# A change to a kernel

A Trainium2 kernel in raw Bass. Each change is traced through the code before it is run; then its result is given, and at the end why.

## The inputs

From the reference program:

~~~python
kernel_name = 'mk_decoder_postln_d1_seqx_r8_cc8c5e'
~~~

The reference program's inputs, by name, type and shape:

~~~text
x: float32 [32, 64, 256]
ctx_2048: float32 [32, 64, 256]
L0_attn_w_project: float32 [768, 256]
L0_attn_w_out: float32 [256, 256]
L0_xattn_Wq: float32 [64, 64]
L0_xattn_bq: float32 [64]
L0_xattn_Wk: float32 [64, 64]
L0_xattn_bk: float32 [64]
L0_xattn_Wv: float32 [64, 64]
L0_xattn_bv: float32 [64]
L0_xattn_Wo: float32 [64, 64]
L0_xattn_bo: float32 [64]
L0_ffn_w1: float32 [1024, 256]
L0_ffn_b1: float32 [1024]
L0_ffn_ln_g: float32 [1024]
L0_ffn_ln_b: float32 [1024]
L0_ffn_w2: float32 [256, 1024]
L0_ffn_b2: float32 [256]
~~~

## The kernel

This version passes the check below. Parts that the changes do not touch are left out, as marked.

~~~python
import itertools
from contextlib import ExitStack
import numpy as np
import concourse.bass as bass
from concourse import mybir
ALU = mybir.AluOpType
ACT = mybir.ActivationFunctionType
AXL = mybir.AxisListType
F32 = mybir.dt.float32
BF16 = mybir.dt.bfloat16
F16 = mybir.dt.float16
P = 128
D = 256
NPAIR = 16
SEQ = 64
SH, SD = 16, 16
XH, XC = 8, 8
INNER = 1024
EPS = 1e-5
MASK = -4.0e9
ROUND = 12582912.0
ROUND16, OFF16 = ROUND + 0x6600, 1536.0
PART_SLOT = {"q": (0, 1, 2), "k": (1, 2, 0)}
HALF, HH = 64, XH // 2
ROW_M = 6 * XC
K_MAX, K_EXP = ROW_M, ROW_M + 2
XW = ("qA", "qB", "kA", "kB", "v", "o")
XBIAS = ("qA", "qB", "kA", "kB", "v", "o")
ROTATED = XBIAS[0:4]
AHEAD = 14
class Pair:
    def __init__(self, turn, off):
        self.turn, self.off = turn, off
        self.v = 2 * turn + off
        self.p = off % 2
        self.uses = turn + off // 2
        self.ring, self.rounds = off % 3, off // 3
        self.slot, self.laps = off % 4, off // 4
    def plus(self, n):
        return Pair(self.turn, self.off + n)
class Event:
    def __init__(self, sem, steps):
        self.sem, self.steps = sem, steps
    def at(self, pair, step):
        return self.steps * pair.v + step
def build_layer(nc, x, xT, ctx, wpT, woT, xW, xB, rows, w1T, w2T, attn_tables, rotary_tables, out):
    with ExitStack() as outer:
        es = outer
        def sb(name, shape, dt=F32):
            return es.enter_context(nc.sbuf_tensor(name, shape, dt))
        def bank(name, dt=F32):
            return es.enter_context(nc.psum_tensor(name, [P, 2048 // (4 if dt == F32 else 2)], dt))
        def sem(name):
            return es.enter_context(nc.semaphore(name))
        def event(name, steps=1):
            return Event(sem(name), steps)
# ... lines 57 to 75 left out
        XALL = sb("XALL", [P, NPAIR, D])
# ... lines 77 to 85 left out
        US = sb("US", [P, 2, D])
        RD = sb("RD", [P, 32])
        AN = sb("AN", [P, 2, 2, SEQ])
        AT = sb("AT", [P, D])
        Y2, st2, mv2, rs2 = sb("Y2", [P, D]), sb("st2", [P, 6]), sb("mv2", [P, 2]), sb("rs2", [P, 3])
        sqs = sb("sqs", [P, D])
        g_b = [bank(f"g_b{n}") for n in range(2)]
        ln1 = event("ln1", 7)
        u_sb, ut_ps, u_nrm = event("u_sb"), event("ut_ps"), event("u_nrm", 2)
        at_ps, at_sb, xo_ps = event("at_ps"), event("at_sb"), event("xo_ps")
# ... lines 96 to 98 left out
        GROUPS = (slice(0, NPAIR - 2), slice(NPAIR - 2, NPAIR - 1), slice(NPAIR - 1, NPAIR))
        phase_a = outer.enter_context(ExitStack())
        es = phase_a
        X = sb("X", [P, 2, D])
        XT = sb("XT", [P, 2, 2, P])
        C = sb("C", [P, 4, D])
        QK = sb("QK", [P, 4, P])
        KM = sb("KM", [P, 2, 4, P])
        VS = sb("VS", [P, D])
        VM = sb("VM", [P, 2, D])
        smax = sb("smax", [P, SH])
        SP = sb("SP", [P, SH, SEQ])
        ssum, srec = sb("ssum", [P, SH]), sb("srec", [P, SH])
        PT = sb("PT", [P, 8, P])
        AO = sb("AO", [P, 2, P])
# ... lines 114 to 117 left out
        QA = sb("QA", [P, 6, HH, D], BF16)
        KA = sb("KA", [P, 6, HH, D], BF16)
        VA = sb("VA", [P, 2, 2, 2, XH, 32])
        MX = sb("MX", [P, 2, 2, HH, 2])
        MR = sb("MR", [64, P], BF16)
        PB = sb("PB", [P, 4, 2, D])
# ... lines 124 to 128 left out
        ld_w, ld_rows = [sem(f"ld_w{n}") for n in range(8)], sem("ld_rows")
        s_init, s_pad, s_tab = sem("s_init"), [sem(f"s_pad{r}") for r in range(3)], sem("s_tab")
        NCROSS = 16 * 4
        s_ones, s_late = sem("s_ones"), sem("s_late")
        NINIT, NLATE = 3, 5
# ... lines 134 to 144 left out
        ro_sb = {n: event(n + "_rot", 2) for n in "qk"}
        split = {n: event(n + "_split", 5) for n in "qk"}
        xv_ps, xv_sb = event("xv_ps"), event("xv_sb")
        expand = {n: [sem(f"expand_{n}{p}") for p in range(3)] for n in "qk"}
        stored = {n: [sem(f"stored_{n}{p}") for p in range(2)] for n in "qk"}
        parts_hbm = {n: [nc.dram_tensor(f"parts_{n}{p}", (4, P, D), BF16, kind="Internal").ap() for p in range(2)] for n in "qk"}
# ... lines 151 to 156 left out
        WEIGHTS = [((w1f, w1q, k // 4, k % 4), (w2f, w2q, k // 4, k % 4))[k // 4] for k in range(8)]
        W_SUM, W_TOTAL, W_ROUND = 2, 6, 7
        ROWS_PIECE = (D + 3 * INNER) // 4
        NEXPAND, NSTORE = 16 * 4, 16 * 2
        NMROW = 16 * 2
        block = es.enter_context(nc.Block())
        def wait(eng, ev, pair, step):
            eng.wait_ge(ev.sem, ev.at(pair, step))
        def carry_wait():
            nc.vector.tensor_copy(unused[:], half[:])
        def real(pair):
            return 0 <= pair.v < NPAIR
        def fresh(pair):
            return real(pair) and pair.v > 2
        def has(pair, back):
            return not isinstance(pair.v, int) or pair.v >= back
        def tile_at(i, n):
            return i.plus(n // 16), n % 16
        def u_transpose(pe, i, ps):
            wait(pe, u_sb, i, 1)
            for u in range(2):
                for b in range(2):
                    q = 2 * u + b
                    last = nc.tensor.transpose(ps[:, P * q:P * q + P], US[:, b, P * u:P * u + P], ident)
            last.then_inc(ut_ps.sem, 1)
        def att_transpose(pe, i, ps):
            wait(pe, u_nrm, i, 2)
            for u in range(2):
                last = nc.tensor.transpose(ps[:, P * u:P * u + P], AN[:, u].rearrange("p b c -> p (b c)"), ident)
            last.then_inc(at_ps.sem, 1)
        def x_out_proj(pe, i, ps):
            wait(pe, at_sb, i, 1)
            nc.tensor.matmul(ps[:, 0:D], xw["o"], AT[:, :], start=True, stop=True).then_inc(xo_ps.sem, 1)
        def at_copy(act, i, g):
            wait(act, at_ps, i, 1)
            if has(i, 1):
                wait(act, xo_ps, i.plus(-1), 1)
            nc.scalar.activation(AT[:, :], g_b[g][:, 0:D], ACT.Identity, bias=xb["v"]).then_inc(at_sb.sem, 1)
        def square_sum(act, i):
            wait(act, ln2, i, 7)
            if has(i, 1):
                act.wait_ge(s_sq, i.v)
            nc.scalar.activation(sqs[:].unsqueeze(1), XALL[:, bass.ds(i.v, 1), :], ACT.Square,
                                 accum_out=sumsq[:, bass.ds(i.v, 1)]).then_inc(s_sq, 1)
# ... lines 201 to 210 left out
        def norm2_stats(dve, i, g):
            wait(dve, xo_ps, i, 1)
            if has(i, 1):
                wait(dve, ln2, i.plus(-1), 7)
            wait(dve, ln1, i, 7)
            nc.vector.scalar_tensor_tensor(out=Y2[:].unsqueeze(1), in0=g_b[g][:, 0:D].unsqueeze(1), scalar=xb["o"],
                                           in1=XALL[:, bass.ds(i.v, 1), :], op0=ALU.add, op1=ALU.add).then_inc(ln2.sem, 1)
            wait(dve, ln2, i, 1)
            nc.vector.bn_stats(st2[:], Y2[:]).then_inc(ln2.sem, 1)
            wait(dve, ln2, i, 2)
            nc.vector.bn_aggr(mv2[:], st2[:]).then_inc(ln2.sem, 1)
        def norm2(act, i):
            wait(act, ln2, i, 6)
            nc.scalar.activation(XALL[:, i.v, :], Y2[:], ACT.Identity, bias=rs2[:, 2:3], scale=rs2[:, 1:2]).then_inc(ln2.sem, 1)
        def norm2_max(dve, i):
            wait(dve, ln2, i, 7)
            nc.vector.tensor_reduce(amax[:, bass.ds(i.v, 1)], XALL[:, bass.ds(i.v, 1), :], AXL.X, ALU.max,
                                    apply_absolute_value=True).then_inc(s_amax, 1)
        def rstd(pool, ev, i, mv, rs):
            wait(pool, ev, i, 3)
            nc.gpsimd.tensor_tensor(rs[:, 0:1], mv[:, 1:2], epsc[:], ALU.add).then_inc(ev.sem, 1)
            wait(pool, ev, i, 4)
            nc.gpsimd.tensor_tensor(rs[:, 1:2], rs[:, 0:1], half[:], ALU.pow).then_inc(ev.sem, 1)
            wait(pool, ev, i, 5)
            nc.gpsimd.tensor_scalar(rs[:, 2:3], mv[:, 0:1], rs[:, 1:2], -1.0, ALU.mult, ALU.mult).then_inc(ev.sem, 1)
        def mean_square(dve, n):
            c = GROUPS[n]
            dve.wait_ge(s_sq, c.stop)
            nc.vector.tensor_scalar(sumsq[:, c], sumsq[:, c], 1.0 / D, EPS, ALU.mult, ALU.add).then_inc(s_pow, 1)
        def mean_power(pool, n):
            c = GROUPS[n]
            pool.wait_ge(s_pow, 2 * n + 1)
            nc.gpsimd.tensor_tensor(rms[:, c], sumsq[:, c], halves[:, c], ALU.pow).then_inc(s_pow, 1)
        def factors(dve, n):
            def link(ins, step):
                ins.then_inc(s_st, 1)
                dve.wait_ge(s_st, 5 * n + step)
            c = GROUPS[n]
            dve.wait_ge(s_pow, 2 * n + 2)
            link(nc.vector.tensor_tensor(ceil1[:, c], amax[:, c], rms[:, c], ALU.mult), 1)
            link(nc.vector.tensor_scalar(ceil1[:, c], ceil1[:, c], 1e-5, None, ALU.max), 2)
            link(nc.vector.reciprocal(inv1[:, c], ceil1[:, c]), 3)
            link(nc.vector.scalar_tensor_tensor(out=mul1[:, c], in0=inv1[:, c], scalar=127.0, in1=rms[:, c],
                                                op0=ALU.mult, op1=ALU.mult), 4)
            link(nc.vector.tensor_scalar(deq1[:, c], ceil1[:, c], wmean[:, 0:1], 1.0 / 127.0, ALU.mult, ALU.mult), 5)
        def bodies(eng, body):
            for k in range(NPAIR):
                body(Pair(0, k))
        @block.sync
        def _(sp):
            def load_x(a):
                if has(a, 2):
                    wait(sp, ln1, a.plus(-2), 1)
                sp.dma_start(X[:, a.p, :], x[bass.ds(a.v, 1)].rearrange("o p d -> (o p) d")).then_inc(ld_x[a.p], 16)
            def load_xT(a):
                if has(a, 2):
                    wait(sp, qk_ps, a.plus(-2), 1)
                    wait(sp, vs_ps, a.plus(-2), 1)
                sp.dma_start(XT[:, a.p], xT[bass.ds(a.v, 1)].rearrange("o p k t -> (o p) k t")).then_inc(ld_xT[a.p], 16)
            def load_c(j):
                if has(j, 4):
                    wait(sp, xv_ps, j.plus(-4), 1)
                    wait(sp, ro_ps["k"], j.plus(-4), 1)
                sp.dma_start(C[:, j.slot, :], ctx[bass.ds(j.v, 1)].rearrange("o p d -> (o p) d")).then_inc(ld_c[j.slot], 16)
            def store_parts(n, j):
                if has(j, 2):
                    sp.wait_ge(expand[n][j.plus(-2).ring], NEXPAND * (j.plus(-2).rounds + 1))
                wait(sp, split[n], j, 5)
                dst = parts_hbm[n][j.p].rearrange("t r x -> r t x")
                for slots, parts in (((0, 2), (0, 2)), ((2, 4), (1, 3))) if n == "q" else (((0, 3), (0, 3)), ((3, 4), (1, 2))):
                    sp.dma_start(dst[:, slice(*slots)], part[n][:, slice(*parts)]).then_inc(stored[n][j.p], 16)
            def expand_rows(n, j):
                if has(j, 3):
                    wait(sp, e_ps, j.plus(-3), 16)
                elif n == "k":
                    sp.wait_ge(s_pad[j.ring], 2)
                sp.wait_ge(stored[n][j.p], NSTORE * (j.uses + 1))
                dst = {"q": QA, "k": KA}[n]
                for e in range(2):
                    src = parts_hbm[n][j.p].rearrange("t (e c w) x -> e c t (w x)", e=2, c=XC)[e]
                    first = src[:, 0:1].broadcast_to([XC, 3, 2 * HH * D]) if n == "q" else src[:, 0:3]
                    for g, group in enumerate((first, src[:, 1:4])):
                        low = HALF * e + 3 * XC * g
                        sp.dma_start(dst[low:low + 3 * XC, 2 * j.ring:2 * j.ring + 2].rearrange("p b h x -> p (b h x)"),
                                     group).then_inc(expand[n][j.ring], 16)
            def cross_values(a):
                if has(a, 1):
                    wait(sp, ao_ps, a.plus(-1), 1)
                wait(sp, vs_sb, a, 1)
                for b in range(2):
                    src, dst = slice(SEQ * b, SEQ * b + SEQ), slice(SEQ - SEQ * b, 2 * SEQ - SEQ * b)
                    sp.dma_start(VM[dst, b].rearrange("p (j e f) -> p j e f", e=2, f=SD)[:, :, 1 - b],
                                 VS[src, :].rearrange("p (j e f) -> p j e f", e=2, f=SD)[:, :, 1 - b]).then_inc(crossed, 16)
            def load_weights(n):
                w, q, k, c = WEIGHTS[n]
                if k == 0:
                    part_w = w1T[P * (c // 2):P * (c // 2) + P, 512 * (c % 2):512 * (c % 2) + 512]
                    sp.dma_start(w[:, 512 * c:512 * c + 512], part_w).then_inc(ld_w[n], 16)
                else:
                    part_w = w2T.rearrange("(k p) n -> p k n", p=P)[:, 2 * c:2 * c + 2]
                    sp.dma_start(w[:, 512 * c:512 * c + 512].rearrange("p (k n) -> p k n", k=2), part_w).then_inc(ld_w[n], 16)
            def load_rows(n):
                cols = slice(ROWS_PIECE * n, ROWS_PIECE * (n + 1))
                sp.dma_start(row_tab[:, cols], rows.rearrange("(a n) -> a n", a=1)[:, cols].broadcast_to([P, ROWS_PIECE])).then_inc(ld_rows, 16)
            def max_rows(i, b):
                wait(sp, mt_sb, i, 2 * b + 2)
                for m in range(2):
                    sp.dma_start(QA[ROW_M + m:ROW_M + m + HALF + 1:HALF, 2 * i.ring + b].rearrange("e h (u t) -> e (h u) t", u=2),
                                 MR[32 * m:32 * m + 16, :]).then_inc(mrow[i.ring][b], 16)
            p0, p1, p2, p3 = (Pair(0, a) for a in range(4))
            wpk = wpT.rearrange("(k p) n -> p k n", p=P)
            sp.dma_start(wp[:, :, 0:2 * D], wpk[:, :, 0:2 * D]).then_inc(ld_wp, 16)
            sp.dma_start(wp[:, :, 2 * D:3 * D], wpk[:, :, 2 * D:3 * D]).then_inc(ld_wv, 16)
            load_c(p0)
            sp.dma_start(xw_all[:], xW).then_inc(ld_cross, 16)
            sp.dma_start(xb_all[:], xB).then_inc(ld_cross, 16)
            sp.dma_start(rot_tab[:], rotary_tables).then_inc(ld_cross, 16)
            load_xT(p1)
            load_x(p0)
            sp.dma_start(wout[:], woT.rearrange("(k p) n -> p k n", p=P)).then_inc(ld_cross, 16)
            load_c(p1)
            load_x(p1)
            load_c(p2)
            load_c(p3)
            def prologue():
                cross_values(p0)
                load_xT(p2)
                store_parts("k", p0)
                expand_rows("k", p0)
                cross_values(p1)
                load_x(p2)
                store_parts("q", p0)
                expand_rows("q", p0)
                load_xT(p3)
                store_parts("k", p1)
                expand_rows("k", p1)
                cross_values(p2)
                store_parts("q", p1)
                max_rows(p0, 0)
                expand_rows("q", p1)
                load_x(p3)
                store_parts("k", p2)
                load_xT(Pair(0, 4))
                expand_rows("k", p2)
            def body(i):
                nxt, j, a = i.plus(1), i.plus(2), i.plus(3)
                if i.v >= 1 and real(a):
                    load_c(a)
                if real(i):
                    max_rows(i, 1)
                if real(a):
                    cross_values(a)
                if real(j):
                    store_parts("q", j)
                if real(nxt):
                    max_rows(nxt, 0)
                if real(j):
                    expand_rows("q", j)
                if real(i.plus(4)):
                    load_x(i.plus(4))
                if real(a):
                    store_parts("k", a)
                if real(i.plus(5)):
                    load_xT(i.plus(5))
                if W_SUM <= i.v + 1 < W_SUM + 4:
                    for n in range(2 * (i.v + 1 - W_SUM), 2 * (i.v + 1 - W_SUM) + 2):
                        load_weights(n)
                if W_TOTAL <= i.v < W_TOTAL + 4:
                    load_rows(i.v - W_TOTAL)
                if real(a):
                    expand_rows("k", a)
            prologue()
            bodies(sp, body)
        @block.tensor
        def _(pe):
            last_read = {}
            def use(bank, ev, pair, step):
                if bank.name in last_read:
                    pe.wait_ge(*last_read[bank.name])
                last_read[bank.name] = (ev.sem, ev.at(pair, step))
                return bank
            def qk_proj(a, bank):
                pe.wait_ge(ld_xT[a.p], 16 * (a.uses + 1))
                ps = use(bank, qk_sb, a, 1)
                for c in range(4):
                    for k in range(2):
                        last = nc.tensor.matmul(ps[:, P * c:P * c + P], wp[:, k, P * c:P * c + P],
                                                XT[:, a.p, k, :], start=k == 0, stop=k == 1)
                last.then_inc(qk_ps.sem, 1)
            def v_proj(a, bank):
                pe.wait_ge(ld_xT[a.p], 16 * (a.uses + 1))
                ps = use(bank, vs_sb, a, 3)
                for k in range(2):
                    last = nc.tensor.matmul(ps[:, 0:D], XT[:, a.p, k, :], wp[:, k, 2 * D:3 * D], start=k == 0, stop=k == 1)
                last.then_inc(vs_ps.sem, 1)
            def scores(a):
                banks = [use(g_b[r], sc_sub, a, 4 - r) for r in range(2)]
                for r in range(2):
                    rows = slice(HALF * r, HALF * r + HALF)
                    nc.tensor.matmul(banks[r][:, :], identb[rows, :], maskb[rows].rearrange("p h s -> p (h s)"),
                                     start=True, stop=False, skip_group_check=True)
                for c in range(2):
                    wait(pe, km[c], a, 1)
                    for r in range(2):
                        for b in range(2):
                            last = nc.tensor.matmul(g_b[r][SEQ * b:SEQ * b + SEQ, D * c:D * c + D],
                                                    QK[HALF * r:HALF * r + HALF, c, SEQ * b:SEQ * b + SEQ],
                                                    KM[HALF * r:HALF * r + HALF, c, :, SEQ * b:SEQ * b + SEQ],
                                                    start=False, stop=True, skip_group_check=True)
                last.then_inc(sc_ps.sem, 1)
            def transpose_p(a):
                wait(pe, s_norm, a, 1)
                for g in range(2):
                    ps = use(g_b[2 - g], pt_sb, a, g + 1)
                    for j in range(4):
                        h = 2 * (4 * g + j)
                        last = nc.tensor.transpose(ps[:, P * j:P * j + P],
                                                   SP[:, h:h + 2, :].rearrange("p h s -> p (h s)"), ident)
                    last.then_inc(pt_ps.sem, 1)
            def self_pv(a):
                ps = use(g_b[2], ao_sb, a, 1)
                wait(pe, pt_sb, a, 2)
                wait(pe, vs_sb, a, 3)
                pe.wait_ge(crossed, 32 * (a.v + 1))
                for j in range(8):
                    for b in range(2):
                        col = P * (j // 4) + SEQ * b
                        last = nc.tensor.matmul(ps[32 * (j % 4):32 * (j % 4) + 32, col:col + SEQ],
                                                VM[:, b, 32 * j:32 * j + 32], PT[:, j, SEQ * b:SEQ * b + SEQ],
                                                start=True, stop=True)
                last.then_inc(ao_ps.sem, 1)
            def out_proj(a):
                ps = use(g_b[1], ln1, a, 1)
                wait(pe, ao_sb, a, 1)
                for c in range(2):
                    last = nc.tensor.matmul(ps[:, 0:D], AO[:, c, :], wout[:, c, :], start=c == 0, stop=c == 1)
                last.then_inc(op_ps.sem, 1)
            def rotary_proj(n, bank, j):
                pe.wait_ge(ld_cross, NCROSS)
                if n == "q":
                    wait(pe, ln1, j, 7)
                    src = XALL[:, j.v, :]
                else:
                    pe.wait_ge(ld_c[j.slot], 16 * (j.laps + 1))
                    src = C[:, j.slot, :]
                ps = use(bank, ro_sb[n], j, 2)
                nc.tensor.matmul(ps[:, 0:D], xw[n + "A"], src, start=True, stop=True)
                nc.tensor.matmul(ps[:, D:2 * D], xw[n + "B"], src, start=True, stop=True).then_inc(ro_ps[n].sem, 1)
            def xv_proj(v):
                pe.wait_ge(ld_c[v.slot], 16 * (v.laps + 1))
                ps = use(g_b[1], xv_sb, v, 1)
                for s in range(2):
                    last = nc.tensor.matmul(ps[:, P * s:P * s + P], C[:, v.slot, P * s:P * s + P], xw["v"],
                                            start=True, stop=True)
                last.then_inc(xv_ps.sem, 1)
            def max_ready(i, n):
                if n == 0:
                    pe.wait_ge(expand["q"][i.ring], NEXPAND * (i.rounds + 1))
                    pe.wait_ge(expand["k"][i.ring], NEXPAND * (i.rounds + 1))
                if has(i, 1) or n >= 2:
                    pe.wait_ge(mx_red.sem, 16 * i.v + n - 1)
# ... lines 472 to 479 left out
            def max_tile(i, n):
                max_ready(i, n)
                max_head(i, n, 0)
                max_head(i, n, 1)
            def max_transpose(i, b, g):
                ps = use(g_b[g], mt_sb, i, 2 * b + 2)
                wait(pe, mx_red, i, 8 * b + 8)
                nc.tensor.matmul(ps[0:16, 0:P], MX[:, b].rearrange("p e h u -> p (e h u)"), ident,
                                 start=True, stop=True).then_inc(mt_ps.sem, 1)
            def exp_ready(i, n):
                b = n // 8
                if n % 8 == 0:
                    pe.wait_ge(mrow[i.ring][b], NMROW * (i.rounds + 1))
                if has(i, 1) or n >= 2:
                    pe.wait_ge(e_sb.sem, 16 * i.v + n - 1)
# ... lines 495 to 516 left out
            def pv_step(v, m):
                late = int(v >= NPAIR - 2)
                return 16 * v + 2 * m + 2 + late
            def weight_total(g):
                use(g_b[g], Event(s_wq, 0), Pair(0, 0), 1)
                pe.wait_ge(s_wabs, 8)
                pe.wait_ge(s_late, NLATE)
                nc.tensor.matmul(g_b[g][:, 0:8], ones[:], wsum[:].rearrange("p k c -> p (k c)"), start=True, stop=True).then_inc(s_wtot, 1)
# ... lines 525 to 623 left out
        def _(act):
            def qk_copy(a, bank):
                wait(act, qk_ps, a, 1)
                if has(a, 1):
                    wait(act, sc_ps, a.plus(-1), 1)
                    for c in range(2):
                        wait(act, km[c], a.plus(-1), 1)
                nc.scalar.activation(QK[:].rearrange("p c t -> p (c t)"), bank[:, :], ACT.Copy).then_inc(qk_sb.sem, 1)
# ... lines 632 to 642 left out
            def self_exp(a, r):
                wait(act, sc_sub, a, 4 - r)
                part_r = SP[:].rearrange("p (c r k) s -> p c r (k s)", c=2, r=2)[:, :, r]
                nc.scalar.activation(part_r, part_r, ACT.Exp, scale=SD ** -0.5).then_inc(s_exp.sem, 1)
            def pt_copy(a):
                for g in range(2):
                    wait(act, pt_ps, a, g + 1)
                    if has(a, 1):
                        wait(act, ao_ps, a.plus(-1), 1)
                    nc.scalar.activation(PT[:, 4 * g:4 * g + 4, :].rearrange("p j t -> p (j t)"),
                                         g_b[2 - g][:, :], ACT.Copy).then_inc(pt_sb.sem, 1)
            def ao_copy(a):
                wait(act, ao_ps, a, 1)
                if has(a, 1):
                    wait(act, op_ps, a.plus(-1), 1)
                nc.scalar.activation(AO[:].rearrange("p c t -> p (c t)"), g_b[2][:, 0:D], ACT.Copy).then_inc(ao_sb.sem, 1)
            def mt_copy(i, b, g):
                wait(act, mt_ps, i, b + 1)
                before = i.plus(b - 1)
                if b == 1 or has(i, 1):
                    act.wait_ge(mrow[before.ring][1 - b], NMROW * (before.rounds + 1))
                nc.scalar.activation(MR[0:16, :], g_b[g][0:16, 0:P], ACT.Copy, scale=-1.0).then_inc(mt_sb.sem, 1)
            def exp_tile(i, n):
                wait(act, e_ps, i, n + 1)
                if has(i, 1) or n >= 4:
                    act.wait_ge(pv.sem, 8 * i.v + n // 2 - 1)
                nc.scalar.activation(PB[:, n % 4].rearrange("p e t -> p (e t)"), e_b[n % 2][:, :], ACT.Exp,
                                     scale=XC ** -0.5).then_inc(e_sb.sem, 1)
            def u_copy(i):
                wait(act, pv, i, 8)
                if has(i, 1):
                    wait(act, ut_ps, i.plus(-1), 1)
                nc.scalar.activation(US[:].rearrange("p s t -> p (s t)"), u_b[:, :], ACT.Copy).then_inc(u_sb.sem, 1)
            def norm1(a):
                wait(act, ln1, a, 6)
                nc.scalar.activation(XALL[:, a.v, :], Y1[:], ACT.Identity, bias=rs1[:, 2:3], scale=rs1[:, 1:2]).then_inc(ln1.sem, 1)
            def xv_copy(v):
                wait(act, xv_ps, v, 1)
# ... lines 681 to 686 left out
            def weight_sum(n):
                w, q, k, c = WEIGHTS[n]
                act.wait_ge(ld_w[n], 16)
                nc.scalar.activation(q[:].rearrange("p k n -> p (k n)")[:, 512 * c:512 * c + 512], w[:, 512 * c:512 * c + 512],
                                     ACT.Abs, accum_out=wsum[:, k, c:c + 1]).then_inc(s_wabs, 1)
            def weight_round(n):
                w, q, k, c = WEIGHTS[n]
                act.wait_ge(s_wq, 3)
                act.wait_ge(s_late, NLATE)
                nc.scalar.activation(w[:, 512 * c:512 * c + 512], w[:, 512 * c:512 * c + 512], ACT.Identity, bias=rnd[:],
                                     scale=winv[:, k:k + 1]).then_inc(s_wround, 1)
# ... lines 698 to 766 left out
        def k_mask(eng, ops, a, c, ev):
            wait(eng, qk_sb, a, 1)
            if has(a, 1):
                wait(eng, sc_ps, a.plus(-1), 1)
            ops.tensor_tensor(KM[:, c], QK[:, 2 + c, :].unsqueeze(1).broadcast_to([P, 4, P]),
                      kmask.unsqueeze(2).broadcast_to([P, 4, P]), ALU.mult).then_inc(ev[c].sem, 1)
        def ones_rows(ops, r):
            for e in range(2):
                ops.memset(KA[HALF * e + 32:HALF * e + 64, 2 * r:2 * r + 2].rearrange("p a h t -> p (a h t)"),
                           1.0).then_inc(s_pad[r], 1)
        def self_norm(eng, ops, a):
            wait(eng, s_sum, a, 2)
            ops.tensor_tensor(SP[:], SP[:], srec[:].unsqueeze(2).broadcast_to([P, SH, SEQ]),
                              ALU.mult).then_inc(s_norm.sem, 1)
        def split_parts(eng, ops, n, j):
            ev = split[n]
            wait(eng, ro_sb[n], j, 2)
            a, b = rot[n][:, 0, :], rot[n][:, 1, :]
            ops.tensor_tensor(full[n][:], a, b, ALU.add).then_inc(ev.sem, 1)
            if has(j, 1):
                eng.wait_ge(stored[n][1 - j.p], NSTORE * (j.plus(-1).uses + 1))
            s0, s1, s2 = PART_SLOT[n]
            ops.tensor_tensor(part[n][:, s0, :], a, b, ALU.add).then_inc(ev.sem, 1)
            wait(eng, ev, j, 2)
            ops.tensor_tensor(part[n][:, s1, :], full[n][:], part[n][:, s0, :], ALU.subtract).then_inc(ev.sem, 1)
            wait(eng, ev, j, 3)
            ops.tensor_tensor(full[n][:], full[n][:], part[n][:, s0, :], ALU.subtract).then_inc(ev.sem, 1)
            wait(eng, ev, j, 4)
            ops.tensor_tensor(part[n][:, s2, :], full[n][:], part[n][:, s1, :], ALU.subtract).then_inc(ev.sem, 1)
        @block.vector
        def _(dve):
            def row_max(a, r):
                if r == 1:
                    wait(dve, sc_ps, a, 1)
                nc.vector.tensor_reduce(smax[:].rearrange("p (c r k) -> p c r k", c=2, r=2)[:, :, r],
                                        g_b[r][:, :].rearrange("p (c k s) -> p c k s", c=2, s=SEQ),
                                        AXL.X, ALU.max).then_inc(sc_sub.sem, 1)
            def minus_max(a, r):
                wait(dve, sc_sub, a, 2 - r)
                if r == 1 and has(a, 1):
                    wait(dve, pt_ps, a.plus(-1), 2)
                nc.vector.tensor_tensor(SP[:].rearrange("p (c r k) s -> p c r k s", c=2, r=2)[:, :, r],
                                        g_b[r][:, :].rearrange("p (c k s) -> p c k s", c=2, s=SEQ),
                                        smax[:].rearrange("p (c r k) -> p c r k", c=2, r=2)[:, :, r].unsqueeze(3)
                                        .broadcast_to([P, 2, 4, SEQ]), ALU.subtract).then_inc(sc_sub.sem, 1)
            def self_sum(a):
                wait(dve, s_exp, a, 2)
                if has(a, 1):
                    wait(dve, s_norm, a.plus(-1), 1)
                nc.vector.tensor_reduce(ssum[:], SP[:], AXL.X, ALU.add).then_inc(s_sum.sem, 1)
                wait(dve, s_sum, a, 1)
                nc.vector.reciprocal(srec[:], ssum[:]).then_inc(s_sum.sem, 1)
            def norm1_stats(a):
                wait(dve, op_ps, a, 1)
                dve.wait_ge(ld_x[a.p], 16 * (a.uses + 1))
                if has(a, 1):
                    wait(dve, ln1, a.plus(-1), 7)
                nc.vector.tensor_tensor(Y1[:], g_b[1][:, 0:D], X[:, a.p, :], ALU.add).then_inc(ln1.sem, 1)
                wait(dve, ln1, a, 1)
                nc.vector.bn_stats(st1[:], Y1[:]).then_inc(ln1.sem, 1)
                wait(dve, ln1, a, 2)
                nc.vector.bn_aggr(mv1[:], st1[:]).then_inc(ln1.sem, 1)
            def rotate(n, bank, j):
                wait(dve, ro_ps[n], j, 1)
                if has(j, 1):
                    wait(dve, split[n], j.plus(-1), 2)
                for m, tab in ((0, cos), (1, sin)):
                    nc.vector.scalar_tensor_tensor(out=rot[n][:, m, :], in0=bank[:, D * m:D * m + D],
                                                   scalar=xb[n + "AB"[m]], in1=tab[:],
                                                   op0=ALU.add, op1=ALU.mult).then_inc(ro_sb[n].sem, 1)
            def max_tile(i, n):
                b, u, q, e = n // 8, (n // 4) % 2, (n % 4) // 2, 1 - n % 2
                wait(dve, mx_ps, i, n + 1)
                if n % 8 == 0 and has(i, 1):
                    wait(dve, mt_ps, i.plus(-1), b + 1)
                nc.vector.tensor_reduce(MX[:, b, e, 2 * q:2 * q + 2, u],
                                        mx_b[n % 2][:, :].rearrange("p (e s) -> p e s", e=2),
                                        AXL.X, ALU.max).then_inc(mx_red.sem, 1)
            def mt_low(i, b, g):
                wait(dve, mt_sb, i, 2 * b + 1)
                nc.vector.scalar_tensor_tensor(out=MR[32:48, :], in0=g_b[g][0:16, 0:P], scalar=-1.0, in1=MR[0:16, :],
                                               op0=ALU.mult, op1=ALU.subtract).then_inc(mt_sb.sem, 1)
            def weight_clip(n, step):
                w, q, k, c = WEIGHTS[n]
                cols = slice(512 * c, 512 * c + 512)
                if step == 0:
                    dve.wait_ge(s_wround, n + 1)
                    nc.vector.tensor_scalar(w[:, cols], w[:, cols], ROUND, 1.0, ALU.subtract, ALU.min).then_inc(s_wclip, 1)
                else:
                    dve.wait_ge(s_wclip, 4 * (n // 2) + n % 2 + 1)
                    nc.vector.tensor_scalar(q[:].rearrange("p k n -> p (k n)")[:, cols], w[:, cols],
                                            -1.0, None, ALU.max).then_inc(s_wclip, 1)
            def weight_scale():
                dve.wait_ge(s_wtot, 1)
                nc.vector.tensor_reduce(wtot[:], g_b[2][:, 0:8].rearrange("p (k c) -> p k c", k=2), AXL.X, ALU.add).then_inc(s_wq, 1)
                dve.wait_ge(s_wq, 1)
                nc.vector.tensor_scalar(wmean[:], wtot[:], 1.0 / (D * INNER), 1e-5, ALU.mult, ALU.max).then_inc(s_wq, 1)
                dve.wait_ge(s_wq, 2)
                nc.vector.reciprocal(winv[:], wmean[:]).then_inc(s_wq, 1)
            dve.wait_ge(ld_att, 16)
            for r in range(2):
                own = slice(HALF * r, HALF * r + HALF)
                nc.vector.tensor_copy(identb[own, :].rearrange("p (b t) -> p b t", b=2),
                                      ident[own, own].unsqueeze(1).broadcast_to([HALF, 2, HALF])).then_inc(s_tab, 1)
            nc.vector.tensor_copy(maskb[:], mask.unsqueeze(1).broadcast_to([P, 8, SEQ])).then_inc(s_tab, 1)
            def body(i):
                prev, nxt, j, a = i.plus(-1), i.plus(1), i.plus(2), i.plus(3)
                for s in range(16):
                    ahead, n = tile_at(i, s + AHEAD)
                    if real(ahead):
                        max_tile(ahead, n)
                    if s == 2 and real(i):
                        mt_low(i, 1, 0)
                    if s == 2 and real(j):
                        rotate("q", g_b[1], j)
                    if s == 3 and real(prev):
                        u_norm(dve, prev, 2)
                    if s == 4 and fresh(a):
                        row_max(a, 1)
                        row_max(a, 0)
                        minus_max(a, 1)
                    if s == 7 and fresh(a):
                        minus_max(a, 0)
                    if s == 9 and real(a):
                        self_sum(a)
                    if s == 10 and real(nxt):
                        mt_low(nxt, 0, 0)
                    if s == 10 and fresh(a):
                        rotate("k", g_b[2], a)
                    if s == 10 and real(prev):
                        norm2_stats(dve, prev, 1)
                    if s == 14 and real(prev):
                        norm2_max(dve, prev)
                    if s == 15 and real(a):
                        norm1_stats(a)
                    if s == 14 and i.v == W_TOTAL:
                        weight_scale()
                    if s == 4 and i.v == NPAIR - 1:
                        mean_square(dve, 0)
                    if s == 11 and i.v == NPAIR - 1:
                        factors(dve, 0)
                    if s == 1 and W_ROUND <= i.v - 1 < W_ROUND + 4:
                        for step in range(2):
                            for piece in range(2):
                                weight_clip(2 * (i.v - 1 - W_ROUND) + piece, step)
            def prologue():
                p0, p1, p2 = (Pair(0, n) for n in range(3))
                k_mask(dve, nc.vector, p0, 0, km)
                row_max(p0, 1)
                row_max(p0, 0)
                minus_max(p0, 1)
                minus_max(p0, 0)
                rotate("k", e_b[0], p0)
                self_sum(p0)
                self_norm(dve, nc.vector, p0)
                nc.vector.tensor_copy(identh[:], ident).then_inc(s_tab, 1)
                ones_rows(nc.vector, 1)
                norm1_stats(p0)
                row_max(p1, 1)
                row_max(p1, 0)
                rotate("q", mx_b[1], p0)
                split_parts(dve, nc.vector, "q", p0)
                minus_max(p1, 1)
                minus_max(p1, 0)
                self_sum(p1)
                rotate("k", e_b[1], p1)
                max_tile(p0, 0)
                max_tile(p0, 1)
                norm1_stats(p1)
                max_tile(p0, 2)
                row_max(p2, 1)
                row_max(p2, 0)
                minus_max(p2, 1)
                minus_max(p2, 0)
                max_tile(p0, 3)
                rotate("q", g_b[2], p1)
                max_tile(p0, 4)
                max_tile(p0, 5)
                self_sum(p2)
                max_tile(p0, 6)
                max_tile(p0, 7)
                rotate("k", e_b[1], p2)
                max_tile(p0, 8)
                mt_low(p0, 0, 0)
                for n in range(9, AHEAD):
                    max_tile(p0, n)
                norm1_stats(p2)
            prologue()
            bodies(dve, body)
        @block.gpsimd
        def _(pool):
            for t, v in ((epsc, EPS), (half, -0.5)):
                nc.gpsimd.memset(t[:], v).then_inc(s_init, 1)
            nc.gpsimd.memset(VM[:], 0.0).then_inc(s_init, 1)
            for half_cols, v in ((0, 1.0), (1, 0.0)):
                nc.gpsimd.memset(VA[:].rearrange("p a s b h (z c) -> p (a s b h) z c", z=2)[:, :, half_cols], v).then_inc(s_ones, 1)
            for t, v in ((ones, 1.0), (halves, -0.5), (rnd, ROUND), (rnd16, ROUND16), (nrnd16, -OFF16)):
                nc.gpsimd.memset(t[:], v).then_inc(s_late, 1)
            pool.wait_ge(s_ones, 2)
            pool.wait_ge(s_late, NLATE)
            pool.wait_ge(s_init, NINIT)
            ones_rows(nc.gpsimd, 0)
            pool.wait_ge(s_pad[0], 2)
            pool.wait_ge(ld_att, 16)
            def prologue():
                p0, p1, p2 = (Pair(0, n) for n in range(3))
                k_mask(pool, nc.gpsimd, p0, 1, km)
                split_parts(pool, nc.gpsimd, "k", p0)
                for c in range(2):
                    k_mask(pool, nc.gpsimd, p1, c, km)
                wait(pool, km[1], p1, 1)
                rstd(pool, ln1, p0, mv1, rs1)
                wait(pool, ln1, p0, 6)
                ones_rows(nc.gpsimd, 2)
                pool.wait_ge(s_pad[2], 2)
                self_norm(pool, nc.gpsimd, p1)
                for c in range(2):
                    k_mask(pool, nc.gpsimd, p2, c, km)
                split_parts(pool, nc.gpsimd, "k", p1)
                rstd(pool, ln1, p1, mv1, rs1)
                split_parts(pool, nc.gpsimd, "q", p1)
                self_norm(pool, nc.gpsimd, p2)
                split_parts(pool, nc.gpsimd, "k", p2)
            def body(i):
                prev, j, a = i.plus(-1), i.plus(2), i.plus(3)
                if real(j):
                    rstd(pool, ln1, j, mv1, rs1)
                if fresh(a):
                    for c in range(2):
                        k_mask(pool, nc.gpsimd, a, c, km)
                if real(j):
                    split_parts(pool, nc.gpsimd, "q", j)
                if real(a):
                    self_norm(pool, nc.gpsimd, a)
                if i.v == NPAIR - 1:
                    mean_power(pool, 0)
                if real(prev):
                    rstd(pool, ln2, prev, mv2, rs2)
                if real(a):
                    split_parts(pool, nc.gpsimd, "k", a)
            prologue()
            bodies(pool, body)
        phase_a.close()
        g_b.pop()
        es = outer
        H = sb("H", [P, NPAIR, INNER])
        QB = sb("QB", [P, 2, D])
        QT = sb("QT", [P, 2, 2, P], BF16)
        YB = sb("YB", [P, 2, INNER])
        SQ = sb("SQ", [P, INNER])
        Q2 = sb("Q2", [P, 2, INNER])
        Q2T = sb("Q2T", [P, 2, 8, P], BF16)
        sth, mvh, nmh = sb("sth", [P, 2, 12]), sb("mvh", [P, 2, 2]), sb("nmh", [P, 2, 1])
        sc = sb("sc", [P, NPAIR, 8])
        Z, stz, mvz, nmz = sb("Z", [P, 3, D]), sb("stz", [P, 2, 6]), sb("mvz", [P, 2, 2]), sb("nmz", [P, 2, 1])
        base, root = sb("base", [P, 2, 3]), sb("root", [P, 4, 3])
        O = sb("O", [P, 2, D])
        qb, qt_ps, qt_sb = event("qb"), event("qt_ps"), event("qt_sb")
        f_ps, f_sb, silu, xb2 = event("f_ps"), event("f_sb"), event("silu"), event("xb2")
        gelu, hn, shift = event("gelu"), event("hn", 3), event("shift")
        zs, zg, yn, ymax, sqr = event("zs"), event("zg"), event("yn"), event("ymax"), event("sqr")
        s_base, s_root, fac = sem("s_base"), sem("s_root"), event("fac", 4)
        qd, q2_ps, q2_sb, z_ps = event("qd"), event("q2_ps"), event("q2_sb"), event("z_ps")
        zn, zshift, on = event("zn", 3), event("zshift"), event("on")
        st_o = [sem(f"st_o{p}") for p in range(2)]
        b1_banks = outer.enter_context(ExitStack())
        es = b1_banks
        t_b = [bank(f"t_b{n}", F16) for n in range(2)]
        f_b = [es.enter_context(nc.psum_tensor(f"f_b{n}", [P, INNER], F32)) for n in range(2)]
        b1_banks.close()
        es = outer
        r_b = [bank(f"r_b{n}", F16) for n in range(2)]
        z_b = [bank(f"z_b{n}") for n in range(2)]
        block = es.enter_context(nc.Block())
        last = Pair(0, NPAIR - 1)
        TURNS1, TURNS2 = NPAIR + 3, NPAIR + 9
        def low_half(words):
            return words.bitcast(F16).rearrange("p (n two) -> p n two", two=2)[:, :, 0]
        def pair_at(t, lag):
            return Pair(0, t - lag) if 0 <= t - lag < NPAIR else None
        LAG_G, LAG_N, LAG_Z = 1, 5, 7
        BASES = list(itertools.accumulate(sum(pair_at(t, lag) is not None for lag in (LAG_G, LAG_N, LAG_Z))
                                          for t in range(TURNS2)))
        DRAIN = NPAIR + LAG_G + 1
        ROOTS = list(itertools.accumulate(1 if t < DRAIN else 2 for t in range(TURNS2)))
        @block.scalar
        def _(act):
            def first_values(t):
                if i := pair_at(t, 3):
                    wait(act, f_sb, i, 1)
                    nc.scalar.activation(H[:, i.v, :], YB[:, i.p, :], ACT.Silu).then_inc(silu.sem, 1)
                if i := pair_at(t, 0):
                    wait(act, qt_ps, i, 1)
                    if has(i, 2):
                        wait(act, f_ps, i.plus(-2), 1)
                    nc.scalar.activation(QT[:, i.p].rearrange("p k t -> p (k t)"), t_b[i.p][:, 0:D],
                                         ACT.Identity, bias=nrnd16[:]).then_inc(qt_sb.sem, 1)
            def second_values(t):
                if i := pair_at(t, 3):
                    wait(act, shift, i, 1)
                    nc.scalar.activation(H[:, i.v, :], H[:, i.v, :], ACT.Identity, bias=nmh[:, i.p, 0:1],
                                         scale=root[:, (i.v + LAG_G) % 4, 0:1]).then_inc(zs.sem, 1)
                if i := pair_at(t, 0):
                    wait(act, silu, i, 1)
                    nc.scalar.activation(H[:, i.v, :], H[:, i.v, :], ACT.Gelu).then_inc(gelu.sem, 1)
                j = pair_at(t, 6)
                if j:
                    wait(act, fac, j, 3)
                    if has(j, 2):
                        wait(act, q2_ps, j.plus(-2), 1)
                    nc.scalar.activation(Q2[:, j.p, :], H[:, j.v, :], ACT.Identity, bias=rnd16[:],
                                         scale=sc[:, j.v, 6:7]).then_inc(qd.sem, 1)
                if i := pair_at(t, 4):
                    wait(act, yn, i, 1)
                    if has(i, 1):
                        wait(act, sqr, i.plus(-1), 1)
                    nc.scalar.activation(SQ[:], H[:, i.v, :], ACT.Square, accum_out=sc[:, i.v, 0:1]).then_inc(sqr.sem, 1)
                if j:
                    wait(act, q2_ps, j, 1)
                    if has(j, 2):
                        wait(act, z_ps, j.plus(-2), 1)
                    nc.scalar.activation(Q2T[:, j.p].rearrange("p k t -> p (k t)"), r_b[j.p][:, :],
                                         ACT.Identity, bias=nrnd16[:]).then_inc(q2_sb.sem, 1)
            for t in range(TURNS1):
                first_values(t)
                if t == 1:
                    at_copy(act, last, 0)
                if t == 5:
                    norm2(act, last)
                    square_sum(act, last)
            for t in range(TURNS2):
                second_values(t)
        @block.gpsimd
        def _(pool):
            def turn(t):
                if i := pair_at(t, 4):
                    wait(pool, yn, i, 1)
                if (i := pair_at(t, 3)) and i.v != NPAIR - 1:
                    wait(pool, zs, i, 1)
                    nc.gpsimd.tensor_tensor(H[:, i.v, :], H[:, i.v, :], gam, ALU.mult).then_inc(zg.sem, 1)
                if z := pair_at(t, 8):
                    wait(pool, zshift, z, 1)
                    if has(z, 2):
                        pool.wait_ge(st_o[z.p], 16 * z.uses)
                    nc.gpsimd.tensor_scalar(O[:, z.p, :], Z[:, z.ring, :], root[:, (z.v + LAG_Z) % 4, 2:3], nmz[:, z.p, 0:1],
                                            ALU.mult, ALU.add).then_inc(on.sem, 1)
                if t >= DRAIN:
                    for col, lag in ((1, LAG_N), (2, LAG_Z)):
                        if pair_at(t, lag):
                            pool.wait_ge(s_base, BASES[t - 1] + 1 + (1 if col == 1 else BASES[t] - BASES[t - 1]))
                            nc.gpsimd.tensor_tensor(root[:, t % 4, col:col + 1], base[:, t % 2, col:col + 1], halves[:, 0:1],
                                                    ALU.pow).then_inc(s_root, 1)
                        else:
                            pool.sem_inc(s_root, 1)
                elif BASES[t] > (BASES[t - 1] if t else 0):
                    pool.wait_ge(s_base, BASES[t] + 1)
                    nc.gpsimd.tensor_tensor(root[:, t % 4, :], base[:, t % 2, :], halves[:, 0:3], ALU.pow).then_inc(s_root, 1)
                else:
                    pool.sem_inc(s_root, 1)
# ... lines 1126 to 1128 left out
            for n in range(NPAIR):
                wait(pool, qb, Pair(0, n), 1)
                nc.gpsimd.tensor_tensor(XALL[:, n, :], XALL[:, n, :], b2r, ALU.add).then_inc(xb2.sem, 1)
            for t in range(TURNS2):
                turn(t)
# ... lines 1134 to 1177 left out
            def quantise(i):
                if has(i, 2):
                    wait(dve, qt_ps, i.plus(-2), 1)
                nc.vector.tensor_scalar(QB[:, i.p, :], XALL[:, i.v, :], mul1[:, i.v:i.v + 1], ROUND16,
                                        ALU.mult, ALU.add).then_inc(qb.sem, 1)
            def first_bias(i):
                wait(dve, f_ps, i, 1)
                if has(i, 2):
                    wait(dve, silu, i.plus(-2), 1)
                nc.vector.scalar_tensor_tensor(out=YB[:, i.p, :], in0=f_b[i.p][:], scalar=deq1[:, i.v:i.v + 1],
                                               in1=b1r, op0=ALU.mult, op1=ALU.add).then_inc(f_sb.sem, 1)
            def row_added(j):
                if j.v == NPAIR - 1:
                    wait(dve, zs, j, 1)
                    nc.vector.tensor_tensor(H[:, j.v, :], H[:, j.v, :], gam, ALU.mult).then_inc(zg.sem, 1)
                wait(dve, zg, j, 1)
                nc.vector.tensor_tensor(H[:, j.v, :], H[:, j.v, :], bet, ALU.add).then_inc(yn.sem, 1)
            def row_ceiling(f, prev):
                nc.vector.tensor_scalar(sc[:, f.v, 4:5], sc[:, f.v, 1:2], prev[:, 1:2], 1e-5,
                                        ALU.mult, ALU.max).then_inc(fac.sem, 1)
            def row_inverse(f):
                wait(dve, fac, f, 1)
                nc.vector.reciprocal(sc[:, f.v, 5:6], sc[:, f.v, 4:5]).then_inc(fac.sem, 1)
            def row_factors(f, prev):
                wait(dve, fac, f, 2)
                nc.vector.tensor_scalar(sc[:, f.v, 6:7], sc[:, f.v, 5:6], prev[:, 1:2], 127.0,
                                        ALU.mult, ALU.mult).then_inc(fac.sem, 1)
                nc.vector.tensor_scalar(sc[:, f.v, 7:8], sc[:, f.v, 4:5], wmean[:, 1:2], 1.0 / 127.0,
                                        ALU.mult, ALU.mult).then_inc(fac.sem, 1)
            def shift_h(g, prev):
                if has(g, 2):
                    wait(dve, zs, g.plus(-2), 1)
                nc.vector.tensor_scalar(nmh[:, g.p, 0:1], mvh[:, g.p, 0:1], prev[:, 0:1], -1.0,
                                        ALU.mult, ALU.mult).then_inc(shift.sem, 1)
            def shift_z(o, prev):
                if has(o, 2):
                    wait(dve, on, o.plus(-2), 1)
                nc.vector.tensor_scalar(nmz[:, o.p, 0:1], mvz[:, o.p, 0:1], prev[:, 2:3], -1.0,
                                        ALU.mult, ALU.mult).then_inc(zshift.sem, 1)
            def base_n(s, t):
                wait(dve, sqr, s, 1)
                nc.vector.tensor_scalar(base[:, t % 2, 1:2], sc[:, s.v, 0:1], 1.0 / INNER, EPS,
                                        ALU.mult, ALU.add).then_inc(s_base, 1)
            def row_max_abs(j):
                wait(dve, yn, j, 1)
                nc.vector.tensor_reduce(sc[:, j.v, 1:2], H[:, j.v, :], AXL.X, ALU.max,
                                        apply_absolute_value=True).then_inc(ymax.sem, 1)
            def z_sum(z):
                wait(dve, z_ps, z, 1)
                wait(dve, xb2, z, 1)
                if has(z, 3):
                    wait(dve, on, z.plus(-3), 1)
                nc.vector.scalar_tensor_tensor(out=Z[:, z.ring, :], in0=z_b[z.p][:, 0:D], scalar=sc[:, z.v, 7:8],
                                               in1=XALL[:, z.v, :], op0=ALU.mult, op1=ALU.add).then_inc(zn.sem, 1)
            def z_stats(z):
                wait(dve, zn, z, 1)
                nc.vector.bn_stats(stz[:, z.p, :], Z[:, z.ring, :]).then_inc(zn.sem, 1)
            def z_base(z, t):
                wait(dve, zn, z, 2)
                nc.vector.bn_aggr(mvz[:, z.p, :], stz[:, z.p, :]).then_inc(zn.sem, 1)
                wait(dve, zn, z, 3)
                nc.vector.tensor_scalar(base[:, t % 2, 2:3], mvz[:, z.p, 1:2], EPS, None, ALU.add).then_inc(s_base, 1)
# ... lines 1240 to 1317 left out
        def _(sp):
            for n in range(NPAIR):
                j = Pair(0, n)
                wait(sp, on, j, 1)
                sp.dma_start(out[j.v], O[:, j.p, :]).then_inc(st_o[j.p], 16)
            for p in range(2):
                sp.wait_ge(st_o[p], 16 * (NPAIR // 2))
def kernel(x, ctx_2048, L0_attn_w_project, L0_attn_w_out, L0_xattn_Wq, L0_xattn_bq, L0_xattn_Wk, L0_xattn_bk,
# ... lines 1326 to 1329 left out
    def flat(a):
        return np.ascontiguousarray(np.asarray(a))
    x = np.asarray(x)
    def by_parity(c):
        return c.reshape(HH, 2, XC).transpose(1, 2, 0).reshape(-1)
# ... lines 1335 to 1341 left out
    cos = np.tile(np.repeat(np.cos(angle), 2 * HH, axis=0), (2, 1))
    sin = np.tile(np.repeat(np.sin(angle) * sign, 2 * HH, axis=0), (2, 1))
# ... lines 1344 to 1348 left out
    biases = {"qA": np.asarray(L0_xattn_bq)[plain], "qB": np.asarray(L0_xattn_bq)[swap],
              "kA": np.asarray(L0_xattn_bk)[plain], "kB": np.asarray(L0_xattn_bk)[swap],
              "v": np.asarray(L0_xattn_bv), "o": np.asarray(L0_xattn_bo)}
    split = np.arange(2 * XC * 2 * HH).reshape(2 * XC, 2, HH).transpose(1, 0, 2).reshape(2, 64)
    packed = np.arange(64).reshape(2, HH, XC).transpose(1, 0, 2).reshape(-1)
    cross_w, cross_b = np.zeros((P, len(XW), P), np.float32), np.zeros((P, len(XBIAS)), np.float32)
    for b in range(2):
        own = np.arange(64 * b, 64 * b + 64)
        for k, n in enumerate(XW):
            cross_w[64 * b:64 * b + 64, k, split[b] if n in ROTATED else own] = weights[n].T[packed] if n == "o" else weights[n].T
        for k, n in enumerate(XBIAS):
            cross_b[split[b] if n in ROTATED else own, k] = biases[n][packed] if n == "v" else biases[n]
    arrays = {
        "x": flat(x).reshape(NPAIR, P, D),
# ... lines 1363 to 1372 left out
    aps = {n: nc.dram_tensor("in_" + n, a.shape, mybir.dt.from_np(a.dtype), kind="ExternalInput").ap()
           for n, a in arrays.items()}
    aps["out"] = nc.dram_tensor("out_y", (NPAIR, P, D), F32, kind="ExternalOutput").ap()
# ... lines 1376 to 1379 left out
~~~

## The check

Each version is built for the chip and then run in the instruction-level simulator with its race detector on. The run must end, and the outputs must be finite and agree with the reference within bounds. A version can fail by a data race, a semaphore race, a deadlock, NaN or inf, wrong values, a read of memory that it has not written, or a refusal by the build. The simulator fills memory that was never written with NaN and refuses most reads of bytes that still belong to an earlier tile. The race detector takes semaphore waits and drains, with what follows from them, as order. Queue order serves between TensorE's matmuls and transposes, except in the row-tile case below; on another engine it does not order a compute instruction's write after an earlier compute instruction's read, whatever the distance. It also counts as data races, when nothing orders them, two engines on one PSUM bank and 32-partition quadrant, reads included; two matmuls from different row tiles of one tiling mode into one bank and quadrant; and two Pool instructions in which different Q7 cores both read or both write the same 16 partitions, the cores being counted from each operand's start partition. A wait on an engine's compute instruction covers its earlier compute instructions. Most reads of SBUF or PSUM bytes last written under another tensor's name are refused, padding included.

## Change 1, to the kernel above

~~~diff
--- before.py
+++ after.py
@@ -337,10 +337,10 @@
                 load_xT(p2)
                 store_parts("k", p0)
                 expand_rows("k", p0)
+                store_parts("q", p0)
                 cross_values(p1)
+                expand_rows("q", p0)
                 load_x(p2)
-                store_parts("q", p0)
-                expand_rows("q", p0)
                 load_xT(p3)
                 store_parts("k", p1)
                 expand_rows("k", p1)
@@ -924,10 +924,10 @@
                 norm1_stats(p0)
                 row_max(p1, 1)
                 row_max(p1, 0)
+                minus_max(p1, 1)
+                minus_max(p1, 0)
                 rotate("q", mx_b[1], p0)
                 split_parts(dve, nc.vector, "q", p0)
-                minus_max(p1, 1)
-                minus_max(p1, 0)
                 self_sum(p1)
                 rotate("k", e_b[1], p1)
                 max_tile(p0, 0)
@@ -976,13 +976,13 @@
                     k_mask(pool, nc.gpsimd, p1, c, km)
                 wait(pool, km[1], p1, 1)
                 rstd(pool, ln1, p0, mv1, rs1)
-                wait(pool, ln1, p0, 6)
-                ones_rows(nc.gpsimd, 2)
-                pool.wait_ge(s_pad[2], 2)
                 self_norm(pool, nc.gpsimd, p1)
                 for c in range(2):
                     k_mask(pool, nc.gpsimd, p2, c, km)
                 split_parts(pool, nc.gpsimd, "k", p1)
+                wait(pool, split["k"], p1, 5)
+                ones_rows(nc.gpsimd, 2)
+                pool.wait_ge(s_pad[2], 2)
                 rstd(pool, ln1, p1, mv1, rs1)
                 split_parts(pool, nc.gpsimd, "q", p1)
                 self_norm(pool, nc.gpsimd, p2)
~~~

### Trace

1. Hunks.
- Hunk 1, SP prologue: `store_parts("q", p0)` moves ahead of `cross_values(p1)`, and `expand_rows("q", p0)` moves ahead of `load_x(p2)`. It touches `split["q"]`, `stored["q"][0]`, `expand["q"][0]`, `vs_sb`, `ao_ps`, `crossed`, `VM`, `QA`.
- Hunk 2, DVE prologue: `minus_max(p1, 1)` and `minus_max(p1, 0)` move ahead of `rotate("q", mx_b[1], p0)` and `split_parts(dve, ..., "q", p0)`. It touches `SP`, `smax`, `g_b[0..1]`, `sc_sub`, `pt_ps`.
- Hunk 3, Pool prologue: the wait on `ln1` step 6 goes. `ones_rows(nc.gpsimd, 2)` and its `s_pad[2]` wait move behind `split_parts("k", p1)`, after a new `wait(pool, split["k"], p1, 5)`. It touches `KA` slots 4:6.

2. Hunk 1: does `store_parts("q", p0)` need anything that SP now issues later? It holds `wait(sp, split["q"], p0, 5)`, value 5·0+5 = 5, from DVE's `split_parts`. That needs `ro_sb["q"]` ≥ 2 from `rotate`, then `ro_ps["q"]` ≥ 1 from `rotary_proj("q", ..., p0)`, which waits on `ln1` ≥ 7. Besides `load_x(p2)`, what now sits behind it on SP is `cross_values(p1)`. Its printed consumer is `self_pv(p1)` with `crossed` ≥ 32·2 = 64. `self_pv(p1)` also needs `pt_sb` of p1, so `transpose_p(p1)`, `s_norm` ≥ 2, and `self_sum(p1)`. `self_sum(p1)` follows the q split of p0 on DVE in both versions. The passing code therefore forces `rotary_proj("q", p0)` ahead of `transpose_p(p1)` and `self_pv(p1)` on PE. The delay of `crossed` closes no cycle there.

3. Further effects of the delayed `cross_values(p1)`. It reads `VS` and writes `VM`. The next writer of `VS` is the left-out `v_copy(p2)`, presumably gated on `crossed`; those lines and the ACT and PE prologues are left out. The ACT work that the q split needs is `norm1(p0)`, which is early in pair 0's chain. `cross_values` keeps its own waits, `ao_ps` ≥ 1 and `vs_sb` ≥ 3·1+1. `crossed` still climbs 32, 64, 96 in the same order. `expand_rows("q", p0)` waits on `stored["q"][0]` ≥ 32·1, and both stores are issued ahead of it. `load_x(p2)` keeps `ln1` ≥ 1 for slot 0 of `X`. No count changes.

4. Hunk 2: are the waits of `minus_max(p1, ·)` met without the q rotation? With 4 steps per pair, `sc_sub` needs 4+1 = 5 for r = 1 and 4+2 = 6 for r = 0, both given by `row_max(p1, 1)` and `row_max(p1, 0)` directly above. The increments go to 7 and 8 in the old order. For r = 1, `pt_ps` ≥ 2 comes from `transpose_p(p0)`, which precedes `self_pv(p0)` and `out_proj(p0)`; `norm1_stats(p0)` has already waited for `op_ps` ≥ 1. The write of `SP` after p0's transposes is ordered by that wait.

5. Does a bank conflict arise? `minus_max` reads `g_b[1]` and `g_b[0]`, and `rotate` reads `mx_b[1]`. PE reuse of `g_b[r]` goes through `use(g_b[r], sc_sub, a, 4 - r)`, met earlier now. `rotate` and `split_parts` touch `rot`, `full`, `part`, none shared with `minus_max`. No order leaned on their position.

6. Hunk 3, the removed `wait(pool, ln1, p0, 6)`. The neighbours are now `rstd(p0)`'s last `tensor_scalar` writing `rs1[:, 2:3]` and `self_norm(p1)` on `SP`. Every operand starts at partition 0, so each Q7 core stays on its own 16 partitions. Is the later rewrite of `rs1` still ordered? `rstd(p1)` waits on `ln1` ≥ 7+3 = 10, which follows `norm1_stats(p1)` and its wait on `ln1` ≥ 7, hence `norm1(p0)`'s read. Closed by that chain.

7. The moved `ones_rows(nc.gpsimd, 2)` writes `KA[32:64]` and `KA[96:128]`, slots 4:6. These start off partition 0, so under the check's counting, different cores write the same partitions as neighbouring Pool instructions. Before it: the new wait is `split["k"]` ≥ 5·1+5 = 10, the last instruction of Pool's own `split_parts("k", p1)`. A wait covers the engine's earlier instructions, including `self_norm(p1)` and `k_mask(p2)`. After it: `s_pad[2]` ≥ 2 fences `rstd(p1)`. The two memsets touch disjoint partitions.

8. Consumers of the padding. `expand_rows("k", p2)` has ring 2 and `has(j, 3)` false, so `sp.wait_ge(s_pad[2], 2)` holds it until the memsets finish. It then writes partitions 0:48 and 64:112, overlapping the ones rows in order. `max_ready` waits on `expand["k"][2]`, so PE reads follow. Is there a cycle? The memsets need only `split["k"]` = 10, whose `stored["k"][0]` ≥ 32 comes from `store_parts("k", p0)`, early on SP. `store_parts("k", p1)`, ahead of the p2 expansion, already needs that same count.

9. Weighing. No printed wait became unsatisfiable and no semaphore count changed. The riskiest new access is the moved `KA` memset, closed by `wait(pool, split["k"], p1, 5)`, `pool.wait_ge(s_pad[2], 2)` and SP's `s_pad` wait. The remaining doubt is a hang through the left-out ACT order around `v_copy(p2)`. The forecast is a pass.

Verdict before the run: it passes the check (chance of passing: 77 in 100).

### Result

The version passed the check. It also gave the right result on a Trainium2 chip.

## Why change 1 passed

A near version failed with a data race:

~~~text
RaceCondition: Serialization hazard (Pool instruction with Q7 core 2 writing SBUF partitions 32-47 then Pool instruction with Q7 core 0 writing SBUF partitions 32-47): the earlier instruction is Pool instruction #36 and engine Pool is only synchronized with Pool instructions through #35 when the current instruction issues; two Q7 cores both reading, or both writing, the same 16 SBUF partitions at the same time can corrupt data and hang the Pool engine (seen on trn2 hardware). Make the Pool engine wait for the earlier instruction's completion before it issues the current one.
Earlier instruction:
[cut]
~~~

From that version to this one:

~~~diff
--- before.py
+++ after.py
@@ -981,4 +981,5 @@
                     k_mask(pool, nc.gpsimd, p2, c, km)
                 split_parts(pool, nc.gpsimd, "k", p1)
+                wait(pool, split["k"], p1, 5)
                 ones_rows(nc.gpsimd, 2)
                 pool.wait_ge(s_pad[2], 2)
~~~

The weakest place is `ones_rows(nc.gpsimd, 2)`, moved behind `split_parts(pool, nc.gpsimd, "k", p1)`. Its first memset writes `KA` partitions 32:64. In a Pool compute instruction the Q7 cores are counted from the operand's start partition, so core 0 writes partitions 32-47. The instruction ahead of it, the last subtract into `part["k"][:, s2, :]`, starts at partition 0, so core 2 writes 32-47.

The deciding rule is the one the message and the check state: two cores both writing the same 16 partitions need a completion wait or an explicit drain between them, even when the tensors differ. The Trainium skill, in GPSIMD Engine Reference, agrees that consecutive Pool instructions are no barrier between cores.

`wait(pool, split["k"], p1, 5)` asks for 5·1+5 = 10, the increment of that last subtract, and so covers all earlier Pool work. In the passing kernel `wait(pool, ln1, p0, 6)` did this job at the memsets' old place. `pool.wait_ge(s_pad[2], 2)` fences the other side.

The near version lacks the new wait. The last wait inside `split_parts` is step 4, value 9, which covers everything except the final subtract. That fits the message: synchronized through #35, earlier instruction #36, by the code that subtract, the only Pool instruction that value 9 leaves uncovered, followed by the core 0 memset. The near version on a chip: not run.

The trace in hindsight. Step 7 decided it: it saw the memsets start off partition 0, counted the new wait as 10 and found `s_pad[2]` ≥ 2 behind them. Step 3 guessed that the left-out `v_copy(p2)` is gated on `crossed`. Step 2 inferred the order on PE without the left-out PE prologue. The result settles the doubt of steps 3 and 9: no hang arises from delaying `cross_values(p1)`, in the simulator or in the chip run.

To carry over. When a Pool instruction whose operand starts off partition 0 is moved, check that at the new place a wait on completion or an explicit drain stands between it and any Pool instruction before or after it where different Q7 cores both read or both write the same 16 partitions. A helper's inner waits cover its last instruction only if one names that last step.
